# A change to a kernel

A Trainium2 kernel in raw Bass. Each change is traced through the code before it is run; then its result is given, and at the end why.

## The inputs

From the reference program:

~~~python
kernel_name = 'mk_gnn_resnorm_d1_gnn_r32_ce6c53'
~~~

The reference program's inputs, by name, type and shape:

~~~text
x: float32 [3125, 128]
src: int32 [53125]
dst: int32 [53125]
edge_attr_64: float32 [53125, 64]
L0_gnn_u: float32 [1, 4]
L0_gnn_W1: float32 [192, 128]
L0_gnn_b1: float32 [128]
L0_gnn_g1: float32 [128]
L0_gnn_be1: float32 [128]
L0_gnn_W2: float32 [256, 256]
L0_gnn_b2: float32 [256]
L0_gnn_g2: float32 [256]
L0_gnn_be2: float32 [256]
L0_gnn_Wl: float32 [256, 128]
L0_gnn_bl: float32 [128]
~~~

## The kernel

This version passes the check below. Parts that the changes do not touch are left out, as marked.

~~~python
from contextlib import ExitStack
import concourse.bass as bass
from concourse import mybir
F32 = mybir.dt.float32
BF16 = mybir.dt.bfloat16
I32 = mybir.dt.int32
ALU = mybir.AluOpType
ACT = mybir.ActivationFunctionType
AX_X = mybir.AxisListType.X
P = 128
EPS = 1e-5
TINY = 1e-20
TILES = 4
GROUP = TILES * P
U = 4
KEEP = 3
WIN = 64
BEYOND = 64
WIDE = 256
EARLY = 3
# ... lines 21 to 32 stand in the diff
    NAGG = NB * WIDE
    assert NAGG >= N + WIN and NI % 2 == 0
    CH = 4 * PN
    CHUNKS = [(c, min(CH, N - c)) for c in range(0, N, CH)]
# ... lines 37 to 45 left out
    spill = nc.dram_tensor("spill", (NI, P, TILES * F), F32, kind="Internal").ap()
    rc_dram = nc.dram_tensor("rc_dram", (N,), F32, kind="Internal").ap()
    hot_dram = nc.dram_tensor("hot_dram", (NI, P, U * TILES * WIN), BF16, kind="Internal").ap()
    ctx = ExitStack()
    with ctx:
        def sb(name, shape, dt=F32):
            return ctx.enter_context(nc.sbuf_tensor(name, shape, dt))
        def pb(name, shape):
            return ctx.enter_context(nc.psum_tensor(name, shape, F32))
        def sem(name):
            return ctx.enter_context(nc.semaphore(name))
# ... lines 57 to 71 stand in the diff
        srci = sb("srci", [P, TILES, NG], I32)
        loc = sb("loc", [P, TILES, NG])
        basei = sb("basei", [1, NG], I32)
        ident = sb("ident", [P, P])
# ... lines 76 to 78 left out
        ones = sb("ones", [P, 1])
        onesb = sb("onesb", [P, P], BF16)
        epsc = sb("epsc", [P, 1])
# ... lines 82 to 96 left out
        at = NI * KEEP * GF
# ... lines 98 to 135 left out
        assert H2 * N + NT * F + (H2 + H2 + 1) * P <= 9 * KEEP * GF and near <= (NI - 3) * KEEP * GF
        XP = 10
        XW = XP * NT
        XN = PN // XP
        XLAST = (PN - XN * XP) * NT
# ... lines 141 to 147 stand in the diff
        psS = pb("psS", [P, 512])
# ... lines 149 to 157 stand in the diff
        s_w1x = sem("w1x_loaded")
        s_w = sem("w_loaded")
# ... lines 160 to 172 left out
        s_zr = sem("zeros_ready")
        s_tab = sem("table_written")
# ... lines 175 to 190 stand in the diff
        cnt_ps = sem("cnt_psum_ready")
        cnt_placed = sem("cnt_rows_placed")
        s_onesf = sem("ones_ready")
        cnt_summed = sem("cnt_columns_summed")
# ... lines 195 to 197 left out
        s_sqrt1 = sem("bn1_sqrt")
        s_uin = sem("diag_u_ready")
        s_ups = sem("u_spread")
        reload = sem("group_back")
        slot_passed = sem("slot_passed")
        hot_saved = sem("hot_saved")
        hot_back = [sem(f"hot_back{i}") for i in range(2)]
        sums_over = sem("sums_over")
        s_masked = sem("edgeless_marked")
        s_cc = sem("counts_compact")
        s_rc = sem("reciprocals_ready")
# ... lines 209 to 246 left out
        C_SUM, C_G, C_BE, C_B1, C_M, C_Q, C_V, C_SD, C_R, C_S, C_T, C_U, C_AG = range(13)
        k2 = col[:, 14:20]
        rootc = col[:, 22:23]
        def c(i, n=1):
# ... lines 251 to 260 stand in the diff
            return isinstance(i, int) and U * i + q < back_by
        def normalise(act, b, zv, zov):
# ... lines 263 to 267 left out
        def counts_out(q):
            q.dma_start(cntc[0:PN, :], cnt[0:1, 0:N]).then_inc(s_cc, 16)
        def counts_to_dram(q):
            q.wait_ge(s_rc, 2)
            q.dma_start(rc_dram.rearrange("(p t) -> p t", t=NT), cntc[0:PN, :]).then_inc(s_rcd, 16)
        def counts_back(q, k):
# ... lines 274 to 277 left out
            q.dma_start(cnt[:, cut], rc_dram[cut].partition_broadcast(P)).then_inc(s_rcb, 16)
# ... lines 279 to 283 left out
        def general(dve, resg):
            iota0, now = giota[:, 0:WIDE], giota[:, WIDE:2 * WIDE]
            dve.tensor_copy(work[0:1, 2, 0:NG], basei[0:1, :]).then_inc(g_base, 1)
# ... lines 287 to 293 stand in the diff
            dve.tensor_tensor(loc[:, :, :], loc[:, :, :],
                              psT[0][:, 0:NG].unsqueeze(1).broadcast_to([P, TILES, NG]), ALU.add).then_inc(g_iota, 1)
            with dve.Fori(0, NI) as i:
                for q in range(U):
# ... lines 298 to 304 left out
                    with dve.Fori(0, NB) as b:
                        dve.wait_ge(g_iota, (NB + 1) * g + b + 2)
                        for j in range(TILES):
                            last = dve.tensor_scalar(ghot[:, j * WIDE:(j + 1) * WIDE], now,
                                                     loc[:, j, bass.ds(g, 1)], None, ALU.is_equal)
                        last.then_inc(g_hot, 1)
                        dve.wait_ge(g_hot, NB * g + b + 1)
                        dve.tensor_scalar(now, now, float(WIDE), None, ALU.add).then_inc(g_iota, 1)
# ... lines 313 to 316 left out
                        dve.tensor_tensor(n, n, psH[1][:, 0:WIDE], ALU.add).then_inc(g_added, 1)
                        dve.wait_ge(g_added, NB * g + b + 1)
            none = res[:, NI * KEEP * GF - NAGG:NI * KEEP * GF]
            dve.tensor_scalar(none, cnt[:, :], 0.0, None, ALU.is_equal).then_inc(g_added, 1)
            dve.wait_ge(g_added, NB * NG + 1)
            dve.sem_inc(s_masked, 1)
            dve.tensor_scalar(none, none, c(C_U), -1.0, ALU.mult, ALU.mult).then_inc(g_added, 1)
# ... lines 324 to 329 left out
        def _(sp):
# ... lines 331 to 337 left out
            sp.dma_start(w1e[0:FE, 0, :], W1[F:F + FE, :]).then_inc(s_cols, 16)
            sp.dma_start(w1e[FE:P, 1, :], W1[F:F + FE, :]).then_inc(s_cols, 16)
            sp.dma_start(w2x, W2[0:F, :]).then_inc(s_cols, 16)
            for k, v in ((C_G, g1), (C_BE, be1), (C_B1, b1)):
# ... lines 342 to 354 stand in the diff
            for part in YSAVES:
                t, n = part[0][0], sum(w for _, w in part)
# ... lines 357 to 360 left out
            for k, v in enumerate((g2, be2, b2)):
# ... lines 362 to 373 stand in the diff
                sp.dma_start((hotb, hotb2)[par][:, :, :].rearrange("p q w -> p (q w)"),
                             hot_dram[bass.ds(i, 1), :, :].rearrange("a p w -> (a p) w")
                             ).then_inc(hot_back[par], 16)
            def load_back(i):
                sp.wait_ge(m_ready, U * i + 1)
                sp.sem_inc(slot_passed, 1)
                sp.wait_ge(reload, 16 * (i + 1))
                sp.sem_inc(slot_passed, 1)
                sp.dma_start(resg(i, 0), spill[bass.ds(i + 1, 1), :, :].rearrange("a p f -> (a p) f")
                             ).then_inc(reload, 16)
# ... lines 384 to 395 left out
            def load_rest():
# ... lines 397 to 400 left out
                for a, b in CUTS:
                    sp.dma_start(xnv2[a:b, RCN * XTP:NT, :],
                                 x[RCN * XTP * PN:N, :].rearrange("(t p) f -> p t f", p=PN)[a:b]).then_inc(s_nodein, 16)
            def load_weights():
                sp.dma_start(w2, W2[F:2 * F, :]).then_inc(s_nodein, 16)
# ... lines 406 to 415 stand in the diff
                def load_step(i, par):
                    sp.wait_ge(hotf_ready, U * (i - 1))
                    sp.sem_inc(slot_passed, 1)
                    load_hot(i, par)
# ... lines 420 to 428 left out
                with sp.Fori(5, NI // 2) as k:
                    for par in range(2):
                        load_step(2 * k + par, par)
# ... lines 432 to 437 stand in the diff
                    sp.sem_inc(slot_passed, 1)
                    sp.dma_start(back, spill[bass.ds(i, 1), :, :].rearrange("a p f -> (a p) f")
# ... lines 440 to 462 left out
        def _(pool):
            pool.memset(ident[:, :], 0.0).then_inc(s_pool, 1)
# ... lines 465 to 472 left out
            pool.memset(ones[:, :], 1.0)
# ... lines 474 to 480 stand in the diff
                        bass.IndirectOffsetOnAxis(ap=srci[:, j, q:q + 1], axis=0)
                    ).then_inc(x_gathered[q], 16)
# ... lines 483 to 501 stand in the diff
                    pool.wait_ge(s_yps, len(BATCH))
# ... lines 503 to 508 left out
            def add_window(i, q):
                g = U * i + q
                base = nc.values_load(basei[0:1, bass.ds(g, 1)], engines=(mybir.EngineType.Pool,), min_val=0,
                                      max_val=N, skip_runtime_bounds_check_because="dst holds node numbers")
# ... lines 513 to 516 left out
                pool.tensor_tensor(w, w, wsum[:, q, :], ALU.add).then_inc(agg_added, 1)
# ... lines 518 to 536 left out
        def _(pe):
            pe.wait_ge(s_ident, 1)
            def spread_bases():
                pe.wait_ge(s_rowf, 2)
                pe.matmul(psT[0][:, 0:NG], drowb[0:NG, :], ident[0:NG, 0:NG], start=True, stop=True)
                pe.transpose(psT[1][0:1, 0:NG], rowst[0:NG, 2:3], ident[0:NG, 0:NG]).then_inc(s_rowt, 1)
            xtv = xt0.rearrange("f (t p) -> f t p", t=NT)
            LISTS = len(BATCH) - 1
            for b, (t0, n) in enumerate(BATCH):
# ... lines 546 to 552 left out
                for t in range(n):
                    last = pe.matmul(psH[b % 2][0:PN, t * F:(t + 1) * F], xtv[:, t0 + t, :], w1x[:, :],
                                     start=True, stop=True)
                last.then_inc(s_yps, 1)
# ... lines 557 to 588 stand in the diff
                    for j in range(TILES):
# ... lines 590 to 602 stand in the diff
                    pe.wait_ge(x_out, H2 * k)
                for h in range(H2):
# ... lines 605 to 641 stand in the diff
            wide = pe.value_load(rowi[0:1, 0:1], min_val=0, max_val=N)
            def window_sum(i, q):
# ... lines 644 to 648 left out
                for j in range(TILES):
                    n = min(WIN + BEYOND, (TILES - j) * WIN)
                    last = pe.matmul(psA[q][:, 0:n], mx[:, q, j * F:(j + 1) * F], hotf[:, q, j * WIN:j * WIN + n],
                                     start=(j == 0), stop=(j == TILES - 1))
                last.then_inc(summed, 1)
            pe.wait_ge(cnt_whole, len(COLS))
# ... lines 655 to 660 left out
            with pe.Else():
# ... lines 662 to 664 left out
                with pe.Fori(0, NG) as g:
                    with pe.Fori(0, NB) as b:
# ... lines 667 to 671 left out
                        for j in range(TILES):
                            last = pe.matmul(psH[1][:, 0:WIDE], onesf,
# ... lines 674 to 676 left out
            for h in range(H2):
                last = pe.matmul(psX[:, 2 * F + h:2 * F + h + 1], w2[:, h * P:(h + 1) * P], c(C_U), start=True,
# ... lines 679 to 691 left out
            def bias(b):
# ... lines 693 to 700 left out
            for b, (t0, n) in enumerate(BATCH):
                pe.wait_ge(s_h2r, b + 1 if b < DVE_RELU else H2 * (b + 1) - DVE_RELU)
                pe.wait_ge(s_h2rd, min(b + 1, DVE_RELU))
                for t in range(n):
                    o = BANK[b][0:PN, t * F:(t + 1) * F]
                    for h in range(H2):
                        n0 = h * N + (t0 + t) * PN
                        last = pe.matmul(o, h2r[:, n0:n0 + PN], wl[:, h * F:(h + 1) * F], start=False,
                                         stop=(t == n - 1 and h == H2 - 1))
                last.then_inc(s_ops, 1)
# ... lines 711 to 713 left out
        def _(act):
# ... lines 715 to 718 left out
            act.dma_start(dsti.bitcast(I32).rearrange("p (j g) -> p j g", j=TILES), dst).then_inc(s_rows, 16)
            for b, (t, n) in enumerate(BATCH):
                act.wait_ge(s_yps, b + 1)
                act.activation(ysb[0:PN, t * F:(t + n) * F], psH[b % 2][0:PN, 0:n * F], ACT.Copy).then_inc(s_ysb, 1)
            def x_rows_out(q):
                act.wait_ge(xg_turned, q + 1)
# ... lines 725 to 742 stand in the diff
                    act.wait_ge(x_saved, 16 * k)
                for h in range(H2):
                    act.activation(h2x[:, h * XW:h * XW + n * NT], psT[1][:, h * XW:h * XW + n * NT], ACT.Copy).then_inc(x_out, 1)
# ... lines 746 to 802 stand in the diff
                g = U * i + q
                if q == 0:
                    act.wait_ge(hot_back[par], 16 * uses)
                if not first(i, q, 4):
                    act.wait_ge(summed, g - 3)
                act.activation(hotf[:, q, :], (hotb, hotb2)[par][:, q, :], ACT.Copy).then_inc(hotf_ready, 1)
            def window_out(i, q):
# ... lines 810 to 813 left out
                act.activation(wsum[:, q, :], psA[q][:, 0:WIN], ACT.Copy).then_inc(wsum_ready, 1)
# ... lines 815 to 821 left out
            act.wait_ge(prod_ready, NG)
# ... lines 823 to 830 left out
            for n, (c0, cw) in enumerate(CHUNKS):
                act.wait_ge(s_h2, H2 * (n + 1))
# ... lines 833 to 845 left out
            def relu(n):
                c0, cw = CHUNKS[n]
                for h in range(H2 if n >= DVE_RELU else 1):
                    act.activation(h2r[:, h * N + c0:h * N + c0 + cw], h2[:, h * N + c0:h * N + c0 + cw], ACT.Relu,
                                   bias=colh[:, 12 + h:13 + h], scale=colh[:, 10 + h:11 + h]).then_inc(s_h2r, 1)
# ... lines 851 to 860 left out
        def _(dve):
            chain = [0]
            def link(ins):
                chain[0] += 1
                ins.then_inc(s_dv, 1)
# ... lines 866 to 871 left out
            dve.tensor_tensor(w1x[:, :], w1x[:, :], sgn, ALU.mult).then_inc(s_wsgn, 1)
# ... lines 873 to 878 left out
            dve.tensor_tensor(rowst[0:NG, 2:3], rowst[0:NG, 1:2], rowst[0:NG, 0:1], ALU.subtract).then_inc(s_rowf, 1)
            dve.wait_ge(s_cols, 16 * 6)
            for a in range(2):
                last = dve.tensor_tensor(w1e[:, a, :], w1e[:, a, :], sgn, ALU.mult)
            last.then_inc(s_wsgn, 1)
            link(dve.tensor_scalar(c(C_AG), c(C_G), 0.0, 2.0, ALU.is_ge, ALU.mult))
            link(dve.tensor_scalar(c(C_AG), c(C_AG), -1.0, None, ALU.add))
            link(dve.tensor_tensor(c(C_B1), c(C_B1), c(C_AG), ALU.mult))
            link(dve.tensor_tensor(c(C_AG), c(C_G), c(C_AG), ALU.mult))
            link(dve.tensor_scalar(c(C_AG), c(C_AG), TINY, None, ALU.max))
# ... lines 889 to 895 stand in the diff
            link(dve.tensor_reduce(rowc[0:1, 0:1], psT[1][0:1, 0:NG], AX_X, ALU.max))
            dve.tensor_copy(lows, psT[0][0:1, 0:NG])
            link(dve.tensor_copy(basei[0:1, :], psT[0][0:1, 0:NG]))
            link(dve.tensor_tensor(highs, psT[1][0:1, 0:NG], lows, ALU.add))
            dve.memset(col[:, C_M:C_M + 1], 0.0).then_inc(s_idx, 1)
            link(dve.tensor_tensor(highs[:, 0:NG - U], highs[:, 0:NG - U], lows[:, U:NG], ALU.subtract))
# ... lines 902 to 979 stand in the diff
            dve.wait_ge(s_ups, 1)
            def maxes(i, q):
                g = U * i + q
                if not first(i, q, 4):
# ... lines 984 to 986 left out
                else:
                    dve.wait_ge(reload, 16 * (i + 1))
                    hin = back if isinstance(i, int) and i == 0 else resg(i - 1, 0)
                dve.tensor_tensor(tiles(mx[:, q, :]), tiles(hin), negu, ALU.max).then_inc(m_ready, 1)
# ... lines 991 to 996 stand in the diff
                sum_step(0)
                dve.wait_ge(agg_set, 2)
                dve.tensor_scalar(agg[:, :], agg[:, :], c(C_U), -1.0, ALU.mult, ALU.mult).then_inc(agg_set, 1)
# ... lines 1000 to 1006 left out
            dve.tensor_scalar(w2, w2, c(C_S), None, ALU.mult).then_inc(s_w2s, 1)
# ... lines 1008 to 1013 left out
            for n, (c0, cw) in enumerate(CHUNKS):
                for h in range(H2):
# ... lines 1016 to 1018 left out
                    dve.tensor_tensor(hc, BANK[k % len(BANK)][:, 0:cw], hc, ALU.add).then_inc(s_h2, 1)
                dve.wait_ge(s_h2, H2 * n + 1)
# ... lines 1021 to 1042 left out
            for h in range(H2):
                last = dve.scalar_tensor_tensor(out=colh[:, 12 + h:13 + h], in0=colh[:, 14 + h:15 + h],
# ... lines 1045 to 1068 left out
            def row_stats(b):
                t0, n = BATCH[b]
                dve.wait_ge(s_z, b + 1)
                for t in range(t0, t0 + n):
                    ins = dve.bn_stats(b3[:, t, :], zv[:, t, :])
                ins.then_inc(s_rst, 1)
            def join_stats(b):
                t0, n = BATCH[b]
                dve.wait_ge(s_rst, b + 1)
                for t in range(t0, t0 + n):
                    ins = dve.bn_aggr(m3[:, t, :], b3[:, t, :])
# ... lines 1080 to 1106 left out
_INS = ['x', 'src', 'dst', 'edge_attr_64', 'L0_gnn_W1', 'L0_gnn_b1', 'L0_gnn_g1', 'L0_gnn_be1', 'L0_gnn_W2',
        'L0_gnn_b2', 'L0_gnn_g2', 'L0_gnn_be2', 'L0_gnn_Wl', 'L0_gnn_bl']
def kernel(**inputs):
# ... lines 1110 to 1115 left out
    x, src, dst, ea = (given[name] for name in _INS[:4])
    N, F = x.shape
    E, FE = ea.shape
    NT = 25
    NG = -(-E // GROUP)
    def whole_groups(a, fill):
        return np.concatenate([a, np.full((NG * GROUP - E,) + a.shape[1:], fill, a.dtype)])
    src, dst, ea = whole_groups(src, N), whole_groups(dst, N), whole_groups(ea, 0)
    laid = {
        'x': x,
        'x_turned': x.reshape(N // NT, NT, F).transpose(2, 1, 0),
# ... lines 1127 to 1133 stand in the diff
        a = np.ascontiguousarray(a)
        arrays[f"in_{name}"] = a
        args.append(nc.dram_tensor(f"in_{name}", a.shape, mybir.dt.from_np(a.dtype), kind="ExternalInput").ap())
    shape = inputs['x'].shape
# ... lines 1138 to 1141 left out
~~~

## The check

Each version is built for the chip and then run in the instruction-level simulator with its race detector on. The run must end, and the outputs must be finite and agree with the reference within bounds. A version can fail by a data race, a semaphore race, a deadlock, NaN or inf, wrong values, a read of memory that it has not written, or a refusal by the build. The simulator fills memory that was never written with NaN and refuses most reads of bytes that still belong to an earlier tile. The race detector takes semaphore waits and drains, with what follows from them, as order. Queue order serves between TensorE's matmuls and transposes, except in the row-tile case below; on another engine it does not order a compute instruction's write after an earlier compute instruction's read, whatever the distance. It also counts as data races, when nothing orders them, two engines on one PSUM bank and 32-partition quadrant, reads included; two matmuls from different row tiles of one tiling mode into one bank and quadrant; and two Pool instructions in which different Q7 cores both read or both write the same 16 partitions, the cores being counted from each operand's start partition. A wait on an engine's compute instruction covers its earlier compute instructions. Most reads of SBUF or PSUM bytes last written under another tensor's name are refused, padding included.

## Change 1, to the kernel above

~~~diff
--- before.py
+++ after.py
@@ -21,12 +21,12 @@
 QUAD = 32
 def gnn_kernel(nc, E, x, xt, src, dst, dst_rows, ea, W1, b1, g1, be1, W2, b2, g2, be2, Wl, bl, out):
     N, F = x.shape
-    NG, FE = ea.shape[0], ea.shape[1] // 2
+    NI, FE = ea.shape[0], ea.shape[1] // 2
     H2 = W2.shape[1] // P
     NT = 25
     PN = N // NT
-    NI = NG // U
-    assert F == P and FE * 2 == P and NT * PN == N and NG == NI * U and H2 == 2
+    NG = NI * U
+    assert F == P and FE * 2 == P and NT * PN == N and H2 == 2
     assert (NG - 1) * GROUP < E <= NG * GROUP
     YROWS = 25 * P
     NB = (N + WIDE) // WIDE
@@ -57,15 +57,18 @@
         GF = TILES * F
         res = sb("res", [P, NI * KEEP * GF])
         work = sb("work", [P, 6, GF])
-        away = work[:, 0, :]
-        sq = work[:, 4:6, :]
+        away = [work[:, 0, :], work[:, 1, :]]
+        folded = work[:, 3, 2 * F:3 * F]
+        gdiag = work[:, 3, 3 * F:4 * F]
         mx = work[:, 0:4, :]
         onesf = work[:, 3, F:2 * F]
         back = work[:, 4, :]
         work2 = sb("work2", [P, 4, TILES * WIN])
-        eat = work2
+        eat = [work2[:, :, :].rearrange("p q e -> p (q e)"), work[:, 4:6, :].rearrange("p a f -> p (a f)")]
         hotf = work2
         hotb = sb("hotb", [P, U, TILES * WIN], BF16)
+        hotb1 = work[:, 2, :].bitcast(BF16).rearrange("p (q w) -> p q w", q=U)
+        hot = [hotb, hotb1]
         hotb2 = work[:, 5, :].bitcast(BF16).rearrange("p (q w) -> p q w", q=U)
         agg = sb("agg", [P, NAGG])
         cnt = sb("cnt", [P, NAGG])
@@ -141,7 +144,7 @@
         w2x = agg[:, 0:H2 * P]
         h2x = agg[:, 3 * GF:3 * GF + H2 * XW]
         xgt = [agg[:, (1 + k) * GF:(2 + k) * GF] for k in range(2)]
-        assert H2 * XW <= 512 and XLAST and XN + 1 <= (NI * KEEP * GF - N) // (KEEP * GF) - 1
+        assert H2 * XW <= 512 and XLAST and XN % 2 == 0 and XN + 1 <= (NI * KEEP * GF - N) // (KEEP * GF) - 1
         psT = [pb(f"psT{i}", [P, 512]) for i in range(2)]
         psH = [pb(f"psH{i}", [P, GF]) for i in range(2)]
         psC = [pb(f"psC{i}", [P, GF]) for i in range(2)]
@@ -149,9 +152,10 @@
         psX = pb("psX", [P, 512])
         psA = [psH[0], psH[1], psC[0], psC[1]]
         psP = [psH[0], psH[1], psT[0], psC[1]]
+        gram = psX[:, 0:F]
         negu = psX[:, 0:F].unsqueeze(1).broadcast_to([P, TILES, F])
         COLS = [(k, min(512, NAGG - k)) for k in range(0, NAGG, 512)]
-        psK = [psT[1], psC[0], psH[0], psH[1]]
+        psK = [psT[1], psC[0], psH[0]]
         assert NG <= P and WIN * U <= 512
         BANK = [psT[0], psT[1], psS] + psA
         s_x = [sem(f"x_loaded{k}") for k in range(len(XLOADS))]
@@ -175,16 +179,15 @@
         x_ps = sem("w2_x_psum")
         x_out = sem("w2_x_copied")
         x_saved = sem("w2_x_saved")
-        ea_loaded = [sem(f"ea_loaded{i}") for i in range(U)]
+        ea_loaded = [sem(f"ea_loaded{i}") for i in range(2)]
         prod_ready = sem("ea_product_ready")
-        gathered = [sem(f"gathered{i}") for i in range(U)]
+        gathered = [[sem(f"gathered{p}_{i}") for i in range(U)] for p in range(2)]
         x_gathered = [sem(f"x_rows_gathered{i}") for i in range(EARLY)]
         xg_turned = sem("x_rows_turned")
         xg_copied = sem("x_rows_copied")
         h_ready = sem("h_ready")
-        sq_ready = sem("sq_ready")
         h_summed = sem("h_summed")
-        sq_summed = sem("sq_summed")
+        grammed = sem("gram_added")
         s_folded = sem("sums_folded")
         spilled = sem("spilled")
         hotb_ready = sem("hotb_ready")
@@ -251,10 +254,8 @@
             return col[:, i:i + n]
         def resg(i, q):
             return res[:, bass.ds((i * KEEP + q) * GF, GF)]
-        def slot(i, q):
-            return resg(i, q) if q < KEEP else away
-        def sq_fold(k):
-            return sq[:, 0, k * F:(k + 1) * F]
+        def slot(i, par, q):
+            return resg(i, q) if q < KEEP else away[par]
         def tiles(g):
             return g.rearrange("p (j f) -> p j f", j=TILES)
         def first(i, q, back_by):
@@ -287,7 +288,7 @@
             dve.wait_ge(agg_set, 2)
             dve.memset(agg[:, :], 0.0)
             dve.memset(cnt[:, :], 0.0)
-            dve.wait_ge(hot_saved, 16 * NI)
+            dve.wait_ge(hot_back[0], 16)
             for k in range(WIDE // WIN):
                 dve.tensor_scalar(giota[:, k * WIN:(k + 1) * WIN], iota[:, :], float(k * WIN), None, ALU.add)
             dve.wait_ge(g_base, 2)
@@ -342,13 +343,14 @@
                 sp.dma_start(c(k), v.rearrange("(p a) -> p a", a=1)).then_inc(s_cols, 16)
             sp.wait_ge(s_zr, 1)
             sp.dma_start(ytab[N:YROWS, :], zeros[0:YROWS - N, :]).then_inc(s_tab, 16)
-            def load_ea(i, q):
-                if not first(i, q, U):
-                    sp.wait_ge(prod_ready, U * i + q - U + 1)
-                sp.dma_start(eat[:, q, :], ea[bass.ds(i * U + q, 1), :, :].rearrange("g p e -> (g p) e")
-                             ).then_inc(ea_loaded[q], 16)
-            for q in range(U):
-                load_ea(0, q)
+            def load_ea(i, par):
+                if not first(i, 0, 2 * U):
+                    sp.wait_ge(prod_ready, U * (i - 1))
+                sp.dma_start(eat[par], ea[bass.ds(i, 1), :, :].rearrange("i p e -> (i p) e")).then_inc(ea_loaded[par], 16)
+            def spill_out(i, par):
+                sp.wait_ge(h_ready, U * i + U)
+                sp.dma_start(spill[bass.ds(i, 1), :, :].rearrange("a p f -> (a p) f"), away[par]).then_inc(spilled, 16)
+            load_ea(0, 0)
             yv = ytab[0:N, :].rearrange("(p t) f -> p t f", t=NT)
             ysv = ysb[0:PN, :].rearrange("p (t f) -> p t f", t=NT)
             done = 0
@@ -362,12 +364,16 @@
                 for h in range(H2):
                     sp.dma_start(k2[:, 2 * k + h:2 * k + h + 1],
                                  v[h * P:(h + 1) * P].rearrange("(p a) -> p a", a=1)).then_inc(s_nodein, 16)
-            with sp.Fori(1, NI) as i:
-                for q in range(U):
-                    load_ea(i, q)
-            sp.wait_ge(spilled, 16 * NI)
-            sp.wait_ge(hot_saved, 16 * NI)
-            sp.wait_ge(s_folded, 3)
+            load_ea(1, 1)
+            load_ea(2, 0)
+            with sp.Fori(0, NI // 2 - 2) as k:
+                for par in range(2):
+                    spill_out(2 * k + par, par)
+                    load_ea(2 * k + par + 3, 1 - par)
+            spill_out(NI - 4, 0)
+            load_ea(NI - 1, 1)
+            spill_out(NI - 3, 1)
+            spill_out(NI - 2, 0)
             sp.wait_ge(s_wide, 1)
             wide = sp.value_load(rowi[0:1, 0:1], min_val=0, max_val=N)
             def load_hot(i, par):
@@ -406,10 +412,15 @@
                 sp.dma_start(wl.rearrange("p (k c) -> p k c", k=H2), Wl.rearrange("(k p) c -> p k c", k=H2)
                              ).then_inc(s_nodein, 16)
                 sp.dma_start(blr[0:PN, :], bl.partition_broadcast(PN)).then_inc(s_nodein, 16)
+            sp.wait_ge(spilled, 16 * (NI - 1))
+            sp.wait_ge(hot_saved, 16 * (NI - 1))
+            sp.wait_ge(cnt_ps, NI - 1)
+            load_hot(0, 0)
+            sp.wait_ge(prod_ready, NG)
+            sp.dma_start(back, spill[0, :, :]).then_inc(reload, 16)
+            load_hot(1, 1)
+            spill_out(NI - 1, 1)
             with sp.If(wide < WIN):
-                load_hot(0, 0)
-                sp.dma_start(back, spill[0, :, :]).then_inc(reload, 16)
-                load_hot(1, 1)
                 load_back(0)
                 sp.wait_ge(cnt_whole, len(COLS))
                 counts_out(sp)
@@ -432,6 +443,7 @@
                         load_nodes(k - 5, par)
                 load_rest()
             with sp.Else():
+                sp.wait_ge(reload, 16)
                 sp.dma_start(back, spill[0, :, :]).then_inc(g_back, 16)
                 with sp.Fori(1, NI) as i:
                     sp.wait_ge(g_m, U * i)
@@ -474,7 +486,7 @@
             pool.memset(epsc[:, :], EPS)
             pool.drain().then_inc(s_set, 1)
             def gather_x(q):
-                rows = slot(0, q)
+                rows = slot(0, 0, q)
                 for j in range(TILES):
                     pool.indirect_dma_start(
                         rows[:, j * F:(j + 1) * F], None, x,
@@ -483,19 +495,19 @@
             def gather(i, q):
                 g = U * i + q
                 if i >= 2:
-                    pool.wait_ge(h_ready, g - U + 1)
-                if q == KEEP and i:
-                    pool.wait_ge(spilled, 16 * i)
-                    pool.wait_ge(sq_ready, g - U + 1)
-                    pool.wait_ge(h_summed, g - U + 1)
+                    pool.wait_ge(h_ready, g - 2 * U + 1)
+                if q == KEEP and i >= 2:
+                    pool.wait_ge(spilled, 16 * (i - 1))
+                    pool.wait_ge(grammed, g - 2 * U + 1)
+                    pool.wait_ge(h_summed, g - 2 * U + 1)
                 if (i + 1) * KEEP * GF > NI * KEEP * GF - N and q == 0:
                     pool.wait_ge(x_ps, XN + 1)
-                rows = res[:, (i * KEEP + q) * GF:(i * KEEP + q + 1) * GF] if q < KEEP else away
+                rows = res[:, (i * KEEP + q) * GF:(i * KEEP + q + 1) * GF] if q < KEEP else away[i % 2]
                 for j in range(TILES):
                     pool.indirect_dma_start(
                         rows[:, j * F:(j + 1) * F], None, ytab,
                         bass.IndirectOffsetOnAxis(ap=srci[:, j, g:g + 1], axis=0)
-                    ).then_inc(gathered[q], 16)
+                    ).then_inc(gathered[i % 2][q], 16)
             pool.wait_ge(s_src, 16)
             for q in range(EARLY):
                 if q == EARLY - 1:
@@ -557,32 +569,47 @@
             pe.wait_ge(s_idx, 1)
             pe.wait_ge(s_set, 1)
             pe.wait_ge(s_wsgn, 2)
-            def product(i, q):
+            def product(i, par, nth, q):
                 g = U * i + q
-                pe.wait_ge(ea_loaded[q], 16 * (i + 1))
-                if not first(i, q, U):
-                    pe.wait_ge(h_ready, g - U + 1)
+                if q == 0:
+                    pe.wait_ge(ea_loaded[par], 16 * nth)
+                pe.wait_ge(h_ready, g - U + 1)
                 for b in range(2):
-                    last = pe.matmul(psP[q][:, b * 2 * F:(b + 1) * 2 * F], eat[:, q, b * P:(b + 1) * P],
+                    last = pe.matmul(psP[q][:, b * 2 * F:(b + 1) * 2 * F], ea_cols(par, q, b),
                                      w1e[:, :, :].rearrange("p a f -> p (a f)"), start=True, stop=True)
                 last.then_inc(prod_ready, 1)
+            def ea_cols(par, q, b):
+                at = (q * 2 + b) * P
+                return eat[par][:, at:at + P]
+            def gram_step(i, par, q):
+                g = U * i + q
+                last_one = isinstance(i, int) and g == NG - 1
+                pe.wait_ge(h_ready, g + 1)
+                for j in range(TILES):
+                    h = slot(i, par, q)[:, j * F:(j + 1) * F]
+                    ins = pe.matmul(gram, h, h, start=(first(i, q, 1) and j == 0), stop=(last_one and j == TILES - 1))
+                    if last_one:
+                        last = pe.matmul(psT[0][:, 0:1], h, ones[:, :], start=False, stop=(j == TILES - 1))
+                ins.then_inc(grammed, 1)
+                if last_one:
+                    last.then_inc(s_folded, 1)
             def turn_first(q):
                 if q < EARLY:
                     pe.wait_ge(x_gathered[q], 64)
                     if q >= 2:
                         pe.wait_ge(xg_copied, q - 1)
                     for j in range(TILES):
-                        last = pe.transpose(psC[q % 2][:, j * P:(j + 1) * P], slot(0, q)[:, j * F:(j + 1) * F],
+                        last = pe.transpose(psC[q % 2][:, j * P:(j + 1) * P], slot(0, 0, q)[:, j * F:(j + 1) * F],
                                             ident[:, :])
                     last.then_inc(xg_turned, 1)
             def product_first(q):
-                pe.wait_ge(ea_loaded[q], 16)
                 if q == 0:
+                    pe.wait_ge(ea_loaded[0], 16)
                     pe.wait_ge(s_ysb, len(BATCH))
                 if q == 2:
                     pe.wait_ge(s_idx, 1)
                 for b in range(2):
-                    last = pe.matmul(psP[q][:, b * 2 * F:(b + 1) * 2 * F], eat[:, q, b * P:(b + 1) * P],
+                    last = pe.matmul(psP[q][:, b * 2 * F:(b + 1) * 2 * F], ea_cols(0, q, b),
                                      w1e[:, :, :].rearrange("p a f -> p (a f)"), start=(b == 0), stop=(q >= EARLY and b == 1))
                 if q < EARLY:
                     pe.wait_ge(xg_copied, q + 1)
@@ -590,13 +617,13 @@
                         last = pe.matmul(psP[q][:, j * F:(j + 1) * F], xgt[q % 2][:, j * P:(j + 1) * P], w1x[:, :],
                                          start=False, stop=(j == TILES - 1))
                 last.then_inc(prod_ready, 1)
-            def counts(i):
+            def counts(i, par):
                 pe.wait_ge(hotb_ready, U * (i + 1))
                 if not (isinstance(i, int) and i == 0):
-                    pe.wait_ge(cnt_placed, U * i)
+                    pe.wait_ge(cnt_placed, i)
                 for j in range(TILES):
                     last = pe.matmul(psC[0][:, 0:U * WIN].rearrange("p (q w) -> p q w", q=U), onesb[:, :],
-                                     hotb[:, :, j * WIN:(j + 1) * WIN], start=(j == 0), stop=(j == TILES - 1))
+                                     hot[par][:, :, j * WIN:(j + 1) * WIN], start=(j == 0), stop=(j == TILES - 1))
                 last.then_inc(cnt_ps, 1)
             def x_product(k, n):
                 if not (isinstance(k, int) and k == 0):
@@ -605,37 +632,37 @@
                     last = pe.matmul(psT[1][:, h * XW:h * XW + n * NT].rearrange("o (p t) -> o p t", t=NT), w2x[:, h * P:(h + 1) * P],
                                      xtv[:, :, bass.ds(k * XP, n)].rearrange("f t p -> f p t"), start=True, stop=True)
                 last.then_inc(x_ps, 1)
-            def edge_step(i):
+            def edge_step(i, par, nth):
                 for q in range(U):
-                    product(i, q)
-                counts(i)
+                    product(i, par, nth, q)
+                    gram_step(i - 1, 1 - par, q)
+                counts(i, par)
             turn_first(0)
             for q in range(U):
                 if q < U - 1:
                     turn_first(q + 1)
                 product_first(q)
-            counts(0)
+            counts(0, 0)
             x_product(0, XP)
-            edge_step(1)
-            with pe.Fori(2, XN + 1) as i:
-                x_product(i - 1, XP)
-                edge_step(i)
-            x_product(XN, PN - XN * XP)
-            with pe.Fori(XN + 1, NI) as i:
-                edge_step(i)
-            pe.wait_ge(cnt_placed, NG)
+            edge_step(1, 1, 1)
+            for i in range(2, NI):
+                if i <= XN + 1:
+                    x_product(i - 1, XP if i <= XN else PN - XN * XP)
+                edge_step(i, i % 2, i // 2 + 1)
+            pe.wait_ge(cnt_placed, NI)
             pe.wait_ge(s_onesf, 1)
             pe.wait_ge(x_out, H2 * (XN + 1))
-            pe.wait_ge(h_ready, NG - 2)
+            pe.wait_ge(h_ready, NG - U + 1)
             for n, (c0, cw) in enumerate(COLS):
                 if n >= len(psK):
                     pe.wait_ge(cnt_whole, n - len(psK) + 1)
                 pe.matmul(psK[n % len(psK)][:, 0:cw], onesf, cnt[:, c0:c0 + cw], start=True, stop=True
                           ).then_inc(cnt_summed, 1)
-            for k in range(2):
-                pe.wait_ge(s_folded, k + 1)
-                last = pe.matmul(psT[0][:, k:k + 1], sq_fold(k), ones[:, :], start=True, stop=True)
-            last.then_inc(s_folded, 1)
+            for q in range(U - 1):
+                gram_step(NI - 1, 1, q)
+            pe.wait_ge(s_folded, 1)
+            pe.matmul(psT[0][:, 0:1], folded, ones[:, :], start=True, stop=False)
+            gram_step(NI - 1, 1, U - 1)
             pe.wait_ge(s_uin, 1)
             pe.matmul(psX[:, 0:F], onesf, work[:, 3, 0:F], start=True, stop=True).then_inc(s_ups, 1)
             pe.wait_ge(s_wide, 1)
@@ -725,18 +752,10 @@
                 if q >= 2:
                     act.wait_ge(prod_ready, q - 1)
                 act.activation(xgt[q % 2], psC[q % 2][:, :], ACT.Copy).then_inc(xg_copied, 1)
-            def squares(i, q):
-                g = U * i + q
-                act.wait_ge(h_ready, g + 1)
-                if q == KEEP:
-                    act.dma_start(spill[bass.ds(i, 1), :, :].rearrange("a p f -> (a p) f"), away).then_inc(spilled, 16)
-                elif q == KEEP - 1:
-                    act.wait_ge(hotb_ready, U * i + U)
-                    act.dma_start(hot_dram[bass.ds(i, 1), :, :].rearrange("a p w -> (a p) w"),
-                                  hotb[:, :, :].rearrange("p q w -> p (q w)")).then_inc(hot_saved, 16)
-                if not first(i, q, 2):
-                    act.wait_ge(sq_summed, g - 1)
-                act.activation(sq[:, q % 2, :], slot(i, q), ACT.Square).then_inc(sq_ready, 1)
+            def hot_out(i, par):
+                act.wait_ge(hotb_ready, U * i + U)
+                act.dma_start(hot_dram[bass.ds(i, 1), :, :].rearrange("a p w -> (a p) w"),
+                              hot[par][:, :, :].rearrange("p q w -> p (q w)")).then_inc(hot_saved, 16)
             def x_product_out(k, n):
                 act.wait_ge(x_ps, k + 1)
                 if not (isinstance(k, int) and k == 0):
@@ -746,57 +765,40 @@
                 act.wait_ge(x_out, H2 * (k + 1))
                 act.dma_start(h2x_dram[:, :, bass.ds(k * XW, n * NT)],
                               h2x.rearrange("p (h c) -> p h c", h=H2)[:, :, 0:n * NT]).then_inc(x_saved, 16)
-            def counts_out_row(i):
-                bases = [nc.values_load(basei[0:1, bass.ds(U * i + q, 1)], engines=(mybir.EngineType.Activation,),
-                                        min_val=0, max_val=N,
-                                        skip_runtime_bounds_check_because="dst holds node numbers") for q in range(U)]
-                act.wait_ge(cnt_ps, i + 1)
-                if not (isinstance(i, int) and i == 0):
-                    act.wait_ge(cnt_placed, U * i)
-                for q in range(U):
-                    r = QUAD * q
-                    act.activation(cnt[r:r + 1, bass.ds(bases[q], WIN)], psC[0][r:r + 1, q * WIN:(q + 1) * WIN],
-                                   ACT.Copy).then_inc(cnt_placed, 1)
             def whole_counts(n):
                 c0, cw = COLS[n]
                 act.wait_ge(cnt_summed, n + 1)
                 act.activation(cnt[:, c0:c0 + cw], psK[n % len(psK)][:, 0:cw], ACT.Copy).then_inc(cnt_whole, 1)
-            def edge_step(i, k=None, n=XP):
-                for q in range(U):
-                    if isinstance(i, int) and i == 0 and q + 1 < EARLY:
-                        x_rows_out(q + 1)
-                    squares(i, q)
-                    if q == 0 and not (isinstance(i, int) and i == 0):
-                        counts_out_row(i - 1)
-                    if isinstance(i, int) and i == NI - 1 and q == 0:
-                        counts_out_row(i)
-                    if isinstance(i, int) and i == NI - 1 and q in (1, 2):
-                        for m in range(0, 3) if q == 1 else range(3, len(COLS)):
-                            whole_counts(m)
-                    if q == 0 and k is not None:
-                        x_product_out(k, n)
-            x_rows_out(0)
-            edge_step(0)
+            for q in range(EARLY):
+                x_rows_out(q)
+            hot_out(0, 0)
             act.wait_ge(s_tab, TAB)
             act.wait_ge(s_idx, 1)
-            edge_step(1, 0)
-            with act.Fori(2, XN + 1) as i:
-                edge_step(i, i - 1)
-            edge_step(XN + 1, XN, PN - XN * XP)
-            with act.Fori(XN + 2, NI - 1) as i:
-                edge_step(i)
-            edge_step(NI - 1)
+            x_product_out(0, XP)
+            hot_out(1, 1)
+            with act.Fori(1, XN // 2) as k:
+                for par in range(2):
+                    x_product_out(2 * k + par - 1, XP)
+                    hot_out(2 * k + par, par)
+            for i in (XN, XN + 1):
+                x_product_out(i - 1, XP if i == XN else PN - XN * XP)
+                hot_out(i, i % 2)
+            with act.Fori(XN // 2 + 1, NI // 2) as k:
+                for par in range(2):
+                    hot_out(2 * k + par, par)
+            for n in range(len(COLS)):
+                whole_counts(n)
             def mark_edgeless(half):
                 if half == 0:
                     act.wait_ge(cnt_whole, len(COLS))
                     act.wait_ge(x_saved, 16 * (XN + 1))
                 cut = slice(half * NAGG // 2, (half + 1) * NAGG // 2)
                 act.activation(agg[:, cut], cnt[:, cut], ACT.Relu, bias=ones[:, :], scale=-1.0).then_inc(agg_set, 1)
+            mark_edgeless(0)
+            mark_edgeless(1)
             act.activation(rootc, epsc[:, :], ACT.Sqrt)
             act.wait_ge(s_bn1, 4)
-            act.activation(c(C_SD), c(C_V), ACT.Sqrt).then_inc(s_sqrt1, 1)
-            mark_edgeless(0)
-            mark_edgeless(1)
+            act.activation(c(C_SD), c(C_V), ACT.Sqrt, bias=epsc[:, :]).then_inc(s_sqrt1, 1)
             act.wait_ge(s_wide, 1)
             wide = act.value_load(rowi[0:1, 0:1], min_val=0, max_val=N)
             def hot_rows(i, q, par, uses):
@@ -889,7 +891,6 @@
             link(dve.reciprocal(c(C_T), c(C_AG)))
             link(dve.tensor_tensor(c(C_T), c(C_T), c(C_BE), ALU.mult))
             dve.memset(psS[:, :], 0.0)
-            dve.memset(psX[:, :], 0.0)
             dve.wait_ge(s_rowt, 1)
             link(dve.tensor_tensor(loc[:, :, :], loc[:, :, :], psT[0][:, 0:NG].unsqueeze(1).broadcast_to([P, TILES, NG]),
                                    ALU.subtract))
@@ -902,78 +903,84 @@
             link(dve.tensor_reduce(rowc[0:1, 1:2], highs[:, 0:NG - U], AX_X, ALU.max))
             link(dve.tensor_scalar(rowc[0:1, 1:2], rowc[0:1, 1:2], float(WIN), rowc[0:1, 0:1], ALU.add, ALU.max))
             dve.tensor_copy(rowi[0:1, 0:1], rowc[0:1, 1:2]).then_inc(s_wide, 1)
-            def onehot_b(i, q):
+            def onehot_b(i, par, q):
                 g = U * i + q
-                if q == 0 and not (isinstance(i, int) and i == 0):
-                    dve.wait_ge(cnt_ps, i)
-                    dve.wait_ge(hot_saved, 16 * i)
-                dve.tensor_tensor(hotb[:, q, :].rearrange("p (j w) -> p j w", j=TILES),
+                if q == 0 and not first(i, 0, 2 * U):
+                    dve.wait_ge(cnt_ps, i - 1)
+                    dve.wait_ge(hot_saved, 16 * (i - 1))
+                dve.tensor_tensor(hot[par][:, q, :].rearrange("p (j w) -> p j w", j=TILES),
                                   iota[:, :].unsqueeze(1).broadcast_to([P, TILES, WIN]),
                                   loc[:, :, bass.ds(g, 1)].broadcast_to([P, TILES, WIN]), ALU.is_equal).then_inc(hotb_ready, 1)
-            def make_h(i, q):
+            def make_h(i, par, nth, q):
                 g = U * i + q
                 dve.wait_ge(prod_ready, g + 1)
                 if isinstance(i, int) and i == 0 and q < EARLY:
-                    dve.tensor_copy(slot(i, q), psP[q][:, :]).then_inc(h_ready, 1)
+                    dve.tensor_copy(slot(i, par, q), psP[q][:, :]).then_inc(h_ready, 1)
                     return
-                dve.wait_ge(gathered[q], 64 * i if q < EARLY else 64 * (i + 1))
-                dve.tensor_tensor(slot(i, q), psP[q][:, :], slot(i, q), ALU.add).then_inc(h_ready, 1)
-            def sum_h(i, q):
+                dve.wait_ge(gathered[par][q], 64 * (nth - 1) if par == 0 and q < EARLY else 64 * nth)
+                dve.tensor_tensor(slot(i, par, q), psP[q][:, :], slot(i, par, q), ALU.add).then_inc(h_ready, 1)
+            def sum_h(i, par, q):
                 g = U * i + q
                 dve.wait_ge(h_ready, g + 1)
                 if not first(i, q, 1):
                     dve.wait_ge(h_summed, g)
-                dve.tensor_tensor(psS[:, :], slot(i, q), psS[:, :], ALU.add).then_inc(h_summed, 1)
-            def sum_sq(i, q):
-                g = U * i + q
-                dve.wait_ge(sq_ready, g + 1)
-                if not first(i, q, 1):
-                    dve.wait_ge(sq_summed, g)
-                dve.tensor_tensor(psX[:, :], sq[:, q % 2, :], psX[:, :], ALU.add).then_inc(sq_summed, 1)
-            def fold(k, ps):
-                dve.tensor_reduce(sq_fold(k), ps[:, :].rearrange("p (j f) -> p f j", j=TILES), AX_X, ALU.add
-                                  ).then_inc(s_folded, 1)
-            def edge_step(i):
+                dve.tensor_tensor(psS[:, :], slot(i, par, q), psS[:, :], ALU.add).then_inc(h_summed, 1)
+            def place_counts(i):
+                bases = [nc.values_load(basei[0:1, bass.ds(U * i + q, 1)], engines=(mybir.EngineType.DVE,),
+                                        min_val=0, max_val=N,
+                                        skip_runtime_bounds_check_because="dst holds node numbers") for q in range(U)]
+                dve.wait_ge(cnt_ps, i + 1)
+                if not (isinstance(i, int) and i == 0):
+                    dve.wait_ge(cnt_placed, i)
                 for q in range(U):
-                    make_h(i, q)
-                    if isinstance(i, int) and i == NI - 1:
-                        for k in range(1, U if q == 0 else 0):
-                            onehot_b(i, k)
-                    elif q < U - 1:
-                        onehot_b(i, q + 1)
-                    else:
-                        onehot_b(i + 1, 0)
-                    sum_h(i, q)
+                    r = QUAD * q
+                    last = dve.tensor_copy(cnt[r:r + 1, bass.ds(bases[q], WIN)],
+                                           psC[0][r:r + 1, q * WIN:(q + 1) * WIN])
+                last.then_inc(cnt_placed, 1)
+            def edge_step(i, par, nth):
+                for q in range(U):
+                    make_h(i, par, nth, q)
+                    if not (isinstance(i, int) and i == NI - 1):
+                        onehot_b(i + 1, 1 - par, q)
                     if isinstance(i, int) and U * i + q == NG - 1:
-                        dve.wait_ge(h_summed, NG)
-                        dve.wait_ge(sq_summed, NG - 1)
-                        fold(0, psS)
-                    sum_sq(i, q)
+                        break
+                    sum_h(i, par, q)
+                    if q == (0 if isinstance(i, int) and i == NI - 1 else 1):
+                        place_counts(i)
+                    if isinstance(i, int) and i == NI - 1 and q == U - 2:
+                        dve.wait_ge(h_summed, NG - 1)
+                        dve.tensor_reduce(folded, psS[:, :].rearrange("p (j f) -> p f j", j=TILES), AX_X, ALU.add
+                                          ).then_inc(s_folded, 1)
             dve.wait_ge(s_set, 1)
             dve.wait_ge(s_idx, 1)
-            onehot_b(0, 0)
-            edge_step(0)
-            with dve.Fori(1, NI - 1) as i:
-                edge_step(i)
-            edge_step(NI - 1)
-            dve.wait_ge(sq_summed, NG)
-            fold(1, psX)
+            for q in range(U):
+                onehot_b(0, 0, q)
+            edge_step(0, 0, 1)
+            edge_step(1, 1, 1)
+            with dve.Fori(1, NI // 2 - 1) as k:
+                for par in range(2):
+                    edge_step(2 * k + par, par, k + 1)
+            edge_step(NI - 2, 0, NI // 2)
+            edge_step(NI - 1, 1, NI // 2)
             def bn(ins):
                 bnc[0] += 1
                 ins.then_inc(s_bn1, 1)
                 dve.wait_ge(s_bn1, bnc[0])
             bnc = [0]
-            dve.wait_ge(s_folded, 3)
-            bn(dve.tensor_scalar(c(C_M, 2), psT[0][:, 0:2], 1.0 / E, None, ALU.mult))
-            bn(dve.tensor_tensor(c(C_V), c(C_M), c(C_M), ALU.mult))
-            bn(dve.tensor_tensor(c(C_V), c(C_Q), c(C_V), ALU.subtract))
-            bn(dve.tensor_scalar(c(C_V), c(C_V), 0.0, EPS, ALU.max, ALU.add))
+            dve.wait_ge(grammed, NG)
+            bn(dve.scalar_tensor_tensor(out=gdiag, in0=gram, scalar=1.0 / E, in1=ident[:, :], op0=ALU.mult,
+                                        op1=ALU.mult))
+            dve.wait_ge(s_folded, 2)
+            dve.tensor_scalar(c(C_M), psT[0][:, 0:1], 1.0 / E, None, ALU.mult)
+            bn(dve.tensor_reduce(c(C_Q), gdiag, AX_X, ALU.add))
+            bn(dve.scalar_tensor_tensor(out=c(C_V), in0=c(C_M), scalar=c(C_M), in1=c(C_Q), op0=ALU.mult,
+                                        op1=ALU.subtract))
+            bn(dve.tensor_scalar(c(C_V), c(C_V), -1.0, 0.0, ALU.mult, ALU.max))
             bn(dve.tensor_tensor(c(C_M), c(C_M), c(C_B1), ALU.add))
             bn(dve.tensor_tensor(c(C_M), c(C_B1), c(C_M), ALU.subtract))
             dve.wait_ge(s_sqrt1, 1)
             bn(dve.scalar_tensor_tensor(out=c(C_U), in0=c(C_T), scalar=c(C_SD), in1=c(C_M), op0=ALU.mult,
                                         op1=ALU.add))
-            dve.wait_ge(spilled, 16 * NI)
             dve.tensor_scalar(work[:, 3, 0:F], ident[:, :], c(C_U), -1.0, ALU.mult, ALU.mult).then_inc(s_uin, 1)
             bn(dve.reciprocal(c(C_R), c(C_SD)))
             bn(dve.tensor_tensor(c(C_S), c(C_R), c(C_AG), ALU.mult))
@@ -991,6 +998,8 @@
             def sum_step(i):
                 for q in range(U):
                     maxes(i, q)
+            dve.wait_ge(spilled, 16 * NI)
+            dve.wait_ge(hot_saved, 16 * NI)
             dve.wait_ge(s_wide, 1)
             wide = dve.value_load(rowi[0:1, 0:1], min_val=0, max_val=N)
             with dve.If(wide < WIN):
@@ -1127,7 +1136,7 @@
         'src': src.reshape(NG, P, TILES).transpose(1, 2, 0),
         'dst': dst.reshape(NG, P, TILES).transpose(1, 2, 0),
         'dst_rows': dst.reshape(NG, GROUP),
-        'edge_attr': ea.reshape(NG, P, 2, 2, FE).transpose(0, 3, 4, 2, 1).reshape(NG, 2 * FE, 2 * P),
+        'edge_attr': ea.reshape(NG // U, U, P, 2, 2, FE).transpose(0, 4, 5, 1, 3, 2).reshape(NG // U, 2 * FE, U * 2 * P),
     }
     laid.update((name, given[name]) for name in _INS[4:])
     for name, a in laid.items():
~~~

### Trace

1. Hunks in the diff's order.
   - `ea.shape[0]` now gives NI, and NG = NI·U.
   - `away` becomes two slots, work[0] and work[1]. `folded` and `gdiag` take the second half of work[3]. `eat` is work2 and work[4:6]. One-hots alternate between `hotb` and `hotb1` = work[2].
   - XN must be even. `psK` loses psH[1]. `gram` is psX[:, 0:F].
   - `ea_loaded` is split by parity and `gathered` by parity and q. `sq_*` semaphores go and `grammed` comes. `spilled` and `hot_saved` stay single.
   - `general` waits on hot_back[0].
   - SP loads a whole group of ea per DMA, issues the spills, and starts the reload after new waits.
   - Pool's waits step back two groups.
   - PE gets `gram_step`, and `counts` alternates its source. The tail changes.
   - ACT drops the squares and count rows and keeps `hot_out`. `mark_edgeless` moves earlier.
   - DVE builds one-hots a group ahead, places counts, and takes the variance from the gram diagonal.
   - The host layout of edge_attr changes.

2. Layout: NI × 2FE × (U·2·P), axes (group, a, fe, q, b, p). `ea_cols` takes at = (2q+b)·P. The transpose (0,4,5,1,3,2) of (NI,U,P,2,2,FE) gives (NI, axis 4, FE, U, axis 3, P). Formerly (0,3,4,2,1) of (NG,P,2,2,FE) gave (NG, axis 3, FE, axis 2, P), and these are the same axes. One row is U·2·P = 1024 floats, equal to work2's 4·256 and to two GF = 512 slots. The shapes agree.

3. ea buffers. Load 1 goes to eat[1], load 2 to eat[0] after prod_ready ≥ U(2−1) = 4, so group 0 is read. In the loop at k=0, loads 3 and 4 wait for 8 and 12. The last, NI−1, waits for U(NI−2). Can two ea loads be in flight on one semaphore? Load 3 follows prod_ready 8, and group 1's product waited for ea_loaded[1] ≥ 16. Each parity therefore has one load in flight, and the waits `16 * nth` are unambiguous.

4. Gathers. Gather i of slot q uses gathered[i%2][q]. It waits for h_ready ≥ g−2U+1, that is h of group i−2, and that make_h had waited for its gather. One batch of four is in flight per semaphore, total 64. Parity 0 with q < EARLY uses 64(nth−1) because group 0 used x_gathered. This closes.

5. Sum of squares. gram = Σ hᵀh over all tiles, started once at g=0, j=0. Its diagonal is Σh² per feature. C_Q = diag/E, C_V = M·M−Q, times −1 and max 0, and EPS enters through the Sqrt bias. The column sum is ones against `folded` (slots 0..NG−2) plus the last slot's four matmuls. `folded` starts the psT[0] group with start=True after gram_step(NI−1, 2) waited for h_ready NG−1, so DVE has finished reading psP[2] = psT[0]. The values are right.

6. PSUM banks in the tail. psK[0] = psT[1] is free by x_out, psC[0] by cnt_placed NI, and psH[0] by h_ready NG−U+1. DVE reads gram after grammed NG, and the next PE write to psX waits for s_uin. DVE reads psT[0] after s_folded 2. No collision appears.

7. Counts. `place_counts(i)` waits for cnt_ps i+1, copies four single rows at partitions 0, 32, 64 and 96, and increments once. `counts(i)` waits for cnt_placed i. counts(1) needs place_counts(0), at q=1 of DVE's group 0, which needs only counts(0). No cycle arises.

8. Reuse of work. mx over away and hotb1: DVE waits for grammed NG, spilled 16·NI, hot_saved 16·NI and cnt_ps NI. `back` and hotb2 lie over eat[1], and SP waits for prod_ready NG. hotf lies over eat[0], and cnt_ps NI−1 came after product(NI−2). These close.

9. hot_saved. ACT's `hot_out(i)` waits for hotb_ready ≥ 4i+4 and issues one DMA with `.then_inc(hot_saved, 16)`. DVE's `onehot_b(i, ..)` at q=0 waits for `hot_saved, 16 * (i - 1)`, meaning DMAs 0..i−2. Can DMA i−1 already be in flight? Take i=2, inside edge_step(1). The wait is ≥ 16 and is meant for DMA 0, which reads hotb. One-hots 1 were all made in edge_step(0), so hotb_ready 8 may be reached and `hot_out(1)` issued. That DMA also adds 16.

10. Is DMA 0 ordered before DMA 1 by something else? onehot_b(1, 0) has no hot_saved wait, since first(1, 0, 8) holds. Between the two ACT has `s_tab`, `s_idx` and x_product_out(0), and none of their waits concerns hot_saved. A middle trip, i=10, waits for 144 with DMA 9 possibly issued. DMA 9's one-hots waited only for 128, so DMAs 8 and 9 can overlap, and {0..7, 9} gives 144 with DMA 8 still reading hotb. The Trainium skill's DMA page states that completion is not FIFO per issuing engine, and asks for one semaphore per in-flight slot. In the old code the wait was 16·i with only DMAs 0..i−1 issued, so no ambiguity existed.

11. spilled has the same form. At `gather(i, KEEP)` Pool waits for 16(i−1), meaning spills 0..i−2. For i=2, spill 0 is wanted. SP's spill_out(1) needs h_ready 8 and load 3's prod_ready 8, neither tied to spill 0's completion or to the Pool wait. Group 1 uses away[1], whose gather has no spilled wait. Spill 1 may supply the 16 while spill 0 still reads away[0]. Formerly Pool waited for 16·i, the full number issued.

12. SP's `hot_saved, 16 * (NI - 1)` before load_hot(0, 0) is also reached with hot_out(NI−1) possibly in flight. By contrast `spilled, 16 * (NI - 1)` on SP counts every spill issued so far and is sound.

13. Weighing: no cycle, wrong formula or unwritten read was found. The earliest fault is in waits that different DMA completions can meet, in group 2, for both hot_saved and spilled. The consequence would be an overwrite of a buffer still being read, but the ambiguous wait itself comes first. The remaining doubt is whether the detector takes two DMAs of one queue as completing in order. The forecast is a semaphore race.

Verdict before the run: it fails with a semaphore race (chance of passing: 27 in 100).

### Result

The version failed with a semaphore race.

~~~text
SemaphoreRace: Activation (I-3607) increments semaphore 158:hot_saved from 16 to 32 and is not ordered after DVE (I-4090)'s wait for it >= 16, which can be met by Activation (I-3598) (incremented it to 16) and also by this update: on hardware the wait may pass after either.
~~~

## Trying a fix

Step 9 already found this: I-4090 is DVE's wait for 16 on `hot_saved` before one-hots 2, I-3598 the save of group 0, I-3607 that of group 1. Steps 11 and 12 name the same slip, so each parity gets its own `hot_saved` and `spilled`.

~~~diff
--- before.py
+++ after.py
@@ -190,5 +190,5 @@
         grammed = sem("gram_added")
         s_folded = sem("sums_folded")
-        spilled = sem("spilled")
+        spilled = [sem(f"spilled{i}") for i in range(2)]
         hotb_ready = sem("hotb_ready")
         cnt_ps = sem("cnt_psum_ready")
@@ -204,5 +204,5 @@
         reload = sem("group_back")
         slot_passed = sem("slot_passed")
-        hot_saved = sem("hot_saved")
+        hot_saved = [sem(f"hot_saved{i}") for i in range(2)]
         hot_back = [sem(f"hot_back{i}") for i in range(2)]
         sums_over = sem("sums_over")
@@ -350,5 +350,5 @@
             def spill_out(i, par):
                 sp.wait_ge(h_ready, U * i + U)
-                sp.dma_start(spill[bass.ds(i, 1), :, :].rearrange("a p f -> (a p) f"), away[par]).then_inc(spilled, 16)
+                sp.dma_start(spill[bass.ds(i, 1), :, :].rearrange("a p f -> (a p) f"), away[par]).then_inc(spilled[par], 16)
             load_ea(0, 0)
             yv = ytab[0:N, :].rearrange("(p t) f -> p t f", t=NT)
@@ -413,6 +413,7 @@
                              ).then_inc(s_nodein, 16)
                 sp.dma_start(blr[0:PN, :], bl.partition_broadcast(PN)).then_inc(s_nodein, 16)
-            sp.wait_ge(spilled, 16 * (NI - 1))
-            sp.wait_ge(hot_saved, 16 * (NI - 1))
+            for par in range(2):
+                sp.wait_ge(spilled[par], 16 * (NI // 2 - par))
+                sp.wait_ge(hot_saved[par], 16 * (NI // 2 - par))
             sp.wait_ge(cnt_ps, NI - 1)
             load_hot(0, 0)
@@ -498,5 +499,5 @@
                     pool.wait_ge(h_ready, g - 2 * U + 1)
                 if q == KEEP and i >= 2:
-                    pool.wait_ge(spilled, 16 * (i - 1))
+                    pool.wait_ge(spilled[i % 2], 16 * (i // 2))
                     pool.wait_ge(grammed, g - 2 * U + 1)
                     pool.wait_ge(h_summed, g - 2 * U + 1)
@@ -756,5 +757,5 @@
                 act.wait_ge(hotb_ready, U * i + U)
                 act.dma_start(hot_dram[bass.ds(i, 1), :, :].rearrange("a p w -> (a p) w"),
-                              hot[par][:, :, :].rearrange("p q w -> p (q w)")).then_inc(hot_saved, 16)
+                              hot[par][:, :, :].rearrange("p q w -> p (q w)")).then_inc(hot_saved[par], 16)
             def x_product_out(k, n):
                 act.wait_ge(x_ps, k + 1)
@@ -904,9 +905,9 @@
             link(dve.tensor_scalar(rowc[0:1, 1:2], rowc[0:1, 1:2], float(WIN), rowc[0:1, 0:1], ALU.add, ALU.max))
             dve.tensor_copy(rowi[0:1, 0:1], rowc[0:1, 1:2]).then_inc(s_wide, 1)
-            def onehot_b(i, par, q):
+            def onehot_b(i, par, nth, q):
                 g = U * i + q
                 if q == 0 and not first(i, 0, 2 * U):
                     dve.wait_ge(cnt_ps, i - 1)
-                    dve.wait_ge(hot_saved, 16 * (i - 1))
+                    dve.wait_ge(hot_saved[par], 16 * (nth - 1))
                 dve.tensor_tensor(hot[par][:, q, :].rearrange("p (j w) -> p j w", j=TILES),
                                   iota[:, :].unsqueeze(1).broadcast_to([P, TILES, WIN]),
@@ -942,5 +943,5 @@
                     make_h(i, par, nth, q)
                     if not (isinstance(i, int) and i == NI - 1):
-                        onehot_b(i + 1, 1 - par, q)
+                        onehot_b(i + 1, 1 - par, nth + par, q)
                     if isinstance(i, int) and U * i + q == NG - 1:
                         break
@@ -955,5 +956,5 @@
             dve.wait_ge(s_idx, 1)
             for q in range(U):
-                onehot_b(0, 0, q)
+                onehot_b(0, 0, 1, q)
             edge_step(0, 0, 1)
             edge_step(1, 1, 1)
@@ -999,6 +1000,7 @@
                 for q in range(U):
                     maxes(i, q)
-            dve.wait_ge(spilled, 16 * NI)
-            dve.wait_ge(hot_saved, 16 * NI)
+            for par in range(2):
+                dve.wait_ge(spilled[par], 16 * (NI // 2))
+                dve.wait_ge(hot_saved[par], 16 * (NI // 2))
             dve.wait_ge(s_wide, 1)
             wide = dve.value_load(rowi[0:1, 0:1], min_val=0, max_val=N)
~~~

On one parity, the next save or spill needs the one-hots or gather that follow the wait, so its increment comes after that wait. On SP the last odd save is also ordered after the increments counted there. Two semaphores are added; among the new counts are 16 * (i // 2) in Pool and 16 * (nth - 1) in `onehot_b`, which is now passed `nth + par`. The remaining risk is a left-out use of either name, or a second fault that the race hid in the changed tail or buffer reuse. Chance of passing: 72 in 100.

The patched version passed the check.

The run confirms that the last version passes; it was not run on a chip. The patch cures the fault: each parity counts its own saves and spills, so the next increment on a semaphore follows the wait or the increments it counted. The two-buffer overlap stays, at the price of two more semaphores. The message reported one wait, in `onehot_b`; no run tested the Pool and SP hunks alone.

## Why change 1 failed

The rule behind the message is this: for a wait for at least a count of DMA increments, an increment that the wait did not count must be ordered after that wait or after the increments it counted. The Trainium skill's DMA page asks for one semaphore per in-flight slot. Before the change one buffer protected these lines, since save i needed one-hots that waited for every earlier save. A chip could be harmed: engines of the later save may fill the count while others still read `hotb`, and DVE then overwrites it.

The trace in hindsight. The forecast was right; steps 9 and 10 decided it. Step 10's set {0..7, 9} goes too far for a chip: both saves span 128 partitions on one queue, so k = 16, and each engine's increment for save 9 lands after its increment for save 8. The count would be met by a mixture, in which increments from save 9's faster engines stand in for save 8's slower ones. The same goes for step 11's spill 1, which could supply only a part of the 16. The result settles step 13's doubt: the detector does not take two saves of one queue as completing in order. The message does not report the waits of steps 11 and 12, on `spilled` in Pool and `hot_saved` in SP; the patched version makes both per parity.

To carry over. When a buffer becomes two and a wait steps back from the last DMA to the one before, check whether the next DMA's increment on the same semaphore is ordered after that wait or after the increments that the wait counts. If it is ordered after neither, the wait races, and one semaphore per buffer is a cure where, as here, each buffer's next DMA follows the wait or the increments it counts.
